# A change to a kernel

A Trainium2 kernel in raw Bass. Each change is traced through the code before it is run; then its result is given, and at the end why.

## The inputs

The reference program's inputs, by name, type and shape:

~~~text
x: float32 [8, 256, 512]
ctx_512: float32 [8, 256, 128]
L0_ffn_w_gate: float32 [2048, 512]
L0_ffn_w_up: float32 [2048, 512]
L0_ffn_w_down: float32 [512, 2048]
~~~

## The kernel

This version passes the check below. Parts that the changes do not touch are left out, as marked.

~~~python
from contextlib import ExitStack
import numpy as np
import concourse.bass as bass
from concourse import mybir
F32, BF16, F8, U32 = mybir.dt.float32, mybir.dt.bfloat16, mybir.dt.float8e4, mybir.dt.uint32
ALU, ACT, AX = mybir.AluOpType, mybir.ActivationFunctionType, mybir.AxisListType
P = 128
B, S, E = 8, 256, 512
NC = S // P
CTX = 128
D = 16
H, KV = E // D, CTX // D
G = H // KV
HH = H // 2
I = 2048
EC, IC = E // P, I // P
IB = 512
NB = I // IB
Q_TERMS, K_TERMS = (0, 0, 0, 1, 1, 2), (0, 1, 2, 0, 1, 0)
KROWS = D * len(Q_TERMS)
MROWS = KROWS + 3
QW = E + CTX
Q_GROUPS = ((0, 2), (2, 4), (4, 5))
BLK = 32
EPS = 1e-5
EXPONENT = 0x7F800000
MAG = 2.0 ** 22
LAG_STATS = -16
STATS_AHEAD, SOONER = 2, 4
LAG_LN = -15
LAG_QT = -14
LAG_LOW = -3
LAG_HIGH = 2
LAG_NEG = 4
LAG_M = 4
LAG_EXP = 6
LAG_PV = LAG_EXP + 1
LAG_OT = (LAG_EXP + 5, LAG_EXP + 9)
LAG_LN2 = LAG_EXP + 10
LAG_HT = LAG_LN2 + 2
LAG_FFN = LAG_LN2 + 3
LAG_DOWN = LAG_FFN + 2
STEPS = B * KV
DELAYS = (6, 5)
FIRST = LAG_STATS + DELAYS[0]
LAST = STEPS + LAG_DOWN + 2
LONE = STEPS + LAG_EXP
NORM = {"y": 0, "max": 0, "y8": 1, "yq": 1, "h": 2}
LATE_NORM = ({"y": LONE + 2, "max": LONE + 2, "y8": LONE + 2, "yq": LONE + 3, "h": LONE + 4},
             {"y": LONE + 4, "max": LONE + 5, "y8": LONE + 5, "yq": LONE + 6, "h": LONE + 7})
W_STEPS = range(FIRST, FIRST + 24)
LATE = 2
DOWN_SCALE = -32.0
def build(nc, x, ctx, w_gate, w_up, w_down, out):
    stack = ExitStack()
    with stack:
        def sb(name, shape, dt):
            return stack.enter_context(nc.sbuf_tensor(name, shape, dt))
        def ps(name, shape, dt=F32):
            return stack.enter_context(nc.psum_tensor(name, shape, dt))
        def sem(name):
            return stack.enter_context(nc.semaphore(name))
        wT = sb("wT", [P, 3, EC * I], BF16)
        xr = sb("xr", [P, B, NC, E], F32)
        qT = [sb(f"qT{i}", [MROWS, H, S], BF16) for i in range(2)]
        kT = [sb(f"kT{i}", [MROWS, KV, S], BF16) for i in range(3)]
        pt = [sb(f"pt{i}", [P, NC, G * S], F32) for i in range(2)]
        oT = sb("oT", [P, KV, S], F32)
# ... lines 69 to 93 left out
        NBK = E // BLK
        y_max, y_exp, y_inv = (sb(n, [P, NBK], F32) for n in ("y_max", "y_exp", "y_inv"))
        u_max, u_inv = (sb(n, [P, IB // BLK], F32) for n in ("u_max", "u_inv"))
        u_exp = [sb(f"u_exp{i}", [P, IB // BLK], F32) for i in range(2)]
        def part(first, words, dt):
            v = ffn[:, first:first + words]
            return v if dt == F32 else v.bitcast(dt)
# ... lines 101 to 103 left out
        u = [part(first, IB, F32) for first in (2048, 0)]
        u8, u8c, y8, y8c = (part(first, 128, F8) for first in (2816, 2944, 5120, 5248))
        uq, yq = (part(first, 256, BF16) for first in (3328, 5376))
        hT = part(5632, 512, BF16).rearrange("p (t c i) -> p t c i", t=2, c=EC)
        uT = part(4096, 512, BF16).rearrange("p (t c i) -> p t c i", t=2, c=IB // P)
        CH = 1024
        NCHUNK = 3 * I * E // (P * CH)
        WPER = NCHUNK // 3
        WB = CH // BLK
# ... lines 113 to 120 left out
        scores_ps = [ps(f"scores{i}", [P, 2 * S]) for i in range(3)]
# ... lines 122 to 124 left out
        wabs = ps("wabs", [P, CH])
# ... lines 126 to 129 left out
        q_scratch = nc.dram_tensor("q_scratch", [B, 3, QW, S], BF16).ap()
# ... lines 131 to 184 left out
        l2_shift = sem("l2_shift")
        l2_done = sem("l2_done")
        y_maxed = sem("y_maxed")
        y_exped = sem("y_exped")
        y_inved = sem("y_inved")
        y8_done = sem("y8_done")
        y8c_done = sem("y8c_done")
        yq_done = sem("yq_done")
        h_transposed = sem("h_transposed")
        gate_ready = sem("gate_ready")
        up_ready = sem("up_ready")
        th_done = sem("th_done")
        gth_done = sem("gth_done")
        u_done = sem("u_done")
        u_maxed = sem("u_maxed")
        u_exped = sem("u_exped")
        u_inved = sem("u_inved")
        u_kept = sem("u_kept")
        u8_done = sem("u8_done")
        u8c_done = sem("u8c_done")
        uq_done = sem("uq_done")
        u_transposed = sem("u_transposed")
        down_done = sem("down_done")
        down_copied = sem("down_copied")
        out_done = sem("out_done")
        out_stored = sem("out_stored")
        abank_read = sem("abank_read")
        o_copied = sem("o_copied")
        fbank_read = sem("fbank_read")
        w_loaded = [sem(f"w_loaded{i}") for i in range(3)]
        weights = (w_gate, w_up, w_down)
        def chunk_source(n):
            w, k = weights[n // WPER], n % WPER
            if n < 2 * WPER:
                return w[k * 256:(k + 1) * 256, :].rearrange("(r p) h -> p r h", p=P)
            return w[k // 2 * P:k // 2 * P + P, k % 2 * CH:k % 2 * CH + CH].rearrange("p (r h) -> p r h", r=2)
        def stage(s, lag):
            k = s - lag
            return k if 0 <= k < STEPS else None
        def batch(s, lag):
            k = s - lag
            return k // KV if 0 <= k < STEPS and k % KV == 0 else None
        def early(s, lag):
            for b, delay in enumerate(DELAYS):
                if s == lag + KV * b + delay:
                    return b
            b = batch(s, lag)
            return None if b is None or b < len(DELAYS) else b
        def first_stats(s):
            b = early(s + STATS_AHEAD, LAG_STATS)
            if b is not None and b >= SOONER:
                return b
            b = early(s, LAG_STATS)
            return b if b is not None and b < SOONER else None
        def half_batch(s, lag):
            k = s - lag
            return k // 4 if 0 <= k < STEPS and k % 4 == 0 else None
        def q_group(s):
            for b in range(B):
                for group in range(3):
                    if b < len(DELAYS) and s == LAG_QT + KV * b + DELAYS[b] + group:
                        return 3 * b + group
                    if b >= len(DELAYS) and s == LAG_QT + KV * b + (0, 3, 4)[group]:
                        return 3 * b + group
            return None
        def tile(s, lag):
            k = s - lag
            return k // NB if 0 <= k < STEPS and k % NB == 0 else None
        def norm(s, phase):
            for c in range(NC):
                if s == LATE_NORM[c][phase]:
                    return NC * (B - 1) + c
            t = tile(s, LAG_LN2 + NORM[phase])
            return None if t is None or t >= NC * (B - 1) else t
        def second_stats(s):
            if s == LONE + 1:
                return B - 1
            b = batch(s, LAG_LN2)
            return None if b == B - 1 else b
        def chunk(s, lag):
            return W_STEPS.index(s - lag) if s - lag in W_STEPS else None
        def extra_uses(s):
            i = q_group(s)
            if i is not None:
                q = ("q", i)
            else:
                q = None
            i = half_batch(s, LAG_M)
            if i is not None:
                return [q, ("m", i)]
            if q is not None:
                return [q, None]
            for half in range(2):
                b = batch(s, LAG_OT[half])
                if half == 1:
                    b = B - 1 if s == LONE else None if b == B - 1 else b
                if b is not None:
                    return [("o", 4 * b + 2 * half + c) for c in range(NC)]
            return [None, None]
        def in_q(s):
            uses, g = extra_uses(s), stage(s, LAG_PV)
            return g is not None and uses[0] is not None and uses[0][0] == "q" and pv_early(g)
        def values_last(s):
            return in_q(s) or stage(s, 0) is None
        def pv_early(g):
            return g + LAG_PV <= W_STEPS[-1] + 2
        s_bank, s_before, in_bank = {}, {}, {}
        for s in range(FIRST, LAST):
            for n in range(4):
                for kind, g in (("exp", stage(s, LAG_EXP)), ("max", stage(s, 0))):
                    if g is not None:
                        unit = (kind, 4 * g + n)
                        i = len(s_bank) % len(scores_ps)
                        s_bank[unit], s_before[unit], in_bank[i] = scores_ps[i], in_bank.get(i), unit
        a_order, f_order = [], []
        for s in range(FIRST, LAST):
            extra = extra_uses(s)
            g = stage(s, LAG_PV)
            a_order += [extra[0], ("pv", g) if g is not None and pv_early(g) else None, extra[1]]
            uh = [("u", stage(s, LAG_DOWN)), ("h", norm(s, "h"))]
            f_order += uh if s < LONE else uh[::-1]
        a_order = [use for use in a_order if use]
        f_order = [use for use in f_order if use[1] is not None]
        EARLY = sum(use[0] == "pv" for use in a_order)
# ... lines 309 to 312 left out
        def _(sp):
            sp.dma_start(xr[:, 0], x[0].rearrange("(c p) e -> p c e", p=P)).then_inc(x_loaded[0], 16)
            sp.dma_start(qc[:, :, E:QW], ctx[0].rearrange("(c p) e -> p c e", p=P)).then_inc(ctx_loaded, 16)
            for s in range(FIRST, LAST):
                b = early(s, LAG_STATS + 1)
                if b is not None and b + 1 < B:
                    if b + 1 == B - LATE:
                        sp.wait_ge(w_norm, NCHUNK)
                        sp.wait_ge(w_max, NCHUNK)
                    sp.dma_start(xr[:, b + 1], x[b + 1].rearrange("(c p) e -> p c e", p=P)).then_inc(x_loaded[b + 1], 16)
                i = q_group(s - 1)
                if i is not None and i % 3 == 2:
                    b = i // 3
                    sp.wait_ge(abank_read, a_read["q", 3 * b + 2])
                    sp.dma_start(q_scratch[b].rearrange("t (c r) s -> r (t c) s", r=P),
                                 qTs[:, :, :, :].rearrange("r t c s -> r (t c) s")).then_inc(q_stored, 16)
                b = 0 if q_group(s - 1) == 2 else batch(s, LAG_LOW) or None
                if b is not None:
                    sp.wait_ge(q_stored, 16 * (b + 1))
                    if b >= 1:
                        sp.wait_ge(qT_low, 192 * b)
                    if b >= 2:
                        sp.wait_ge(sexp_ready, 4 * (KV * (b - 2) + 4))
                        sp.wait_ge(smax_ready, 4 * (KV * (b - 2) + 4))
                    for t in range(6):
                        rows = slice(D * t, D * t + D)
                        qsrc = q_scratch[b, Q_TERMS[t], 0:E, :].rearrange("(h d) s -> d h s", d=D)
                        ksrc = q_scratch[b, K_TERMS[t], E:QW, :].rearrange("(h d) s -> d h s", d=D)
                        sp.dma_start(qT[b % 2][rows, 0:16, :], qsrc[:, 0:16, :]).then_inc(qT_low, 16)
                        sp.dma_start(kT[b % 3][rows, :, :], ksrc).then_inc(qT_low, 16)
                b = batch(s, LAG_HIGH)
                if b is not None:
                    if b >= 1:
                        sp.wait_ge(qT_high, 96 * b)
                    if b >= 2:
                        sp.wait_ge(sexp_ready, 4 * KV * (b - 1))
                    for t in range(6):
                        rows = slice(D * t, D * t + D)
                        qsrc = q_scratch[b, Q_TERMS[t], 0:E, :].rearrange("(h d) s -> d h s", d=D)
                        sp.dma_start(qT[b % 2][rows, 16:32, :], qsrc[:, 16:32, :]).then_inc(qT_high, 16)
                i = half_batch(s, LAG_M)
                if i is not None:
                    b, h = i // 2, i % 2 * HH
                    sp.wait_ge(abank_read, a_read["m", i])
                    for t in range(3):
                        sp.dma_start(qT[b % 2][KROWS + t:KROWS + t + 1, h:h + HH, :], mT[t * HH:t * HH + HH, :]).then_inc(m_loaded, 16)
                v = stage(s, LAG_DOWN + 1)
                if v is not None and v % NB == NB - 1:
                    t = v // NB
                    sp.wait_ge(out_done, t + 1)
                    sp.dma_start(out[t // NC, (t % NC) * P:(t % NC + 1) * P, :], xr[:, t // NC, t % NC]).then_inc(out_stored, 16)
            sp.wait_ge(out_stored, 16 * B * NC)
        @block.gpsimd
        def _(pool):
# ... lines 367 to 380 left out
            def blocks(t):
                return t.rearrange("p (n o) -> p n o", o=BLK)
            def spread(t):
                n = t.shape[-1]
                return t.rearrange("p (n o) -> p n o", o=1).broadcast_to([P, n, BLK])
            def scale_u(s):
                v = stage(s, LAG_FFN + 1)
                if v is not None:
                    pool.wait_ge(u_inved, v + 1)
                    pool.wait_ge(u8c_done, v)
                    gp.tensor_tensor(blocks(u8), blocks(u[v % 2]), spread(u_inv[:, :]), ALU.mult, saturate=False).then_inc(u8_done, 1)
            def scale_y(s):
                t = norm(s, "y8")
                if t is not None:
                    pool.wait_ge(y_inved, t + 1)
                    pool.wait_ge(y8c_done, t)
                    gp.tensor_tensor(blocks(y8), blocks(y), spread(y_inv[:, :]), ALU.mult, saturate=False).then_inc(y8_done, 1)
            def second_scale(s):
                b = second_stats(s)
                if b is not None:
                    pool.wait_ge(l2_aggr, NC * (b + 1))
                    gp.tensor_scalar(veps2[:, :], meanvar2[:, :, 1], EPS, None, ALU.add).then_inc(l2_veps, 1)
                    pool.wait_ge(l2_veps, b + 1)
                    pool.wait_ge(l2_done, NC * b)
                    gp.tensor_tensor(rstd2[:, :], veps2[:, :], neghalf[:, :], ALU.pow).then_inc(l2_rstd, 1)
                    pool.wait_ge(l2_rstd, b + 1)
                    for c in range(NC):
                        gp.tensor_scalar(shift2[:, c:c + 1], meanvar2[:, c, 0:1], -1.0, rstd2[:, c:c + 1], ALU.mult, ALU.mult).then_inc(l2_shift, 1)
            def restore_u(s):
                v = stage(s, LAG_FFN + 1)
                if v is not None:
                    pool.wait_ge(u8c_done, v + 1)
                    pool.wait_ge(u_transposed, v)
                    gp.tensor_tensor(blocks(uq), blocks(u8c), spread(u_exp[v % 2][:, :]), ALU.mult).then_inc(uq_done, 1)
            def restore_y(s):
                t = norm(s, "yq")
                if t is not None:
                    pool.wait_ge(y8c_done, t + 1)
                    pool.wait_ge(h_transposed, t)
                    gp.tensor_tensor(blocks(yq), blocks(y8c), spread(y_exp[:, :]), ALU.mult).then_inc(yq_done, 1)
            def add_down(v):
                if v is not None and v % NB == NB - 1 and v < STEPS - 1:
                    pool.wait_ge(down_copied, v // NB + 1)
                    xt = xr[:, v // NB // NC, v // NB % NC]
                    gp.tensor_tensor(xt, xt, res[:, :], ALU.add).then_inc(out_done, 1)
            def add_heads(use):
                if use and use[0] == "o":
                    i = use[1]
                    b, half, c = i // 4, i // 2 % 2, i % 2
                    pool.wait_ge(abank_read, a_read["o", i])
                    xh = xr[:, b, c, half * 256:half * 256 + 256]
                    gp.tensor_tensor(xh, xh, att[:, c].rearrange("p h d -> p (h d)"), ALU.add).then_inc(x1_done, 1)
            for s in range(FIRST, LONE):
# ... lines 434 to 443 left out
                    pool.wait_ge(n_two, b + 1)
                    gp.tensor_tensor(ns[:, :, 2, :], nres[:, :, :], ns[:, :, 1, :], ALU.subtract).then_inc(n_three, 1)
                scale_u(s)
                scale_y(s)
                n = chunk(s, 0)
                if n is not None:
                    pool.wait_ge(w_loaded[n % 3], 16 * (n // 3 + 1))
                    pool.wait_ge(w_inv, n + 1)
                    if n >= 2:
                        pool.wait_ge(w_sum, n - 1)
                    gp.tensor_tensor(blocks(wy[n % 2]), blocks(wnat[n % 3]), spread(winv[n % 2][:, :]), ALU.mult).then_inc(w_norm, 1)
                n = chunk(s, 2)
                if n is not None:
                    pool.wait_ge(w_clipped, n + 1)
                    gp.tensor_tensor(blocks(wq[n % 3]), blocks(wq[n % 3]), spread(wexp[n % 3][:, :]), ALU.mult).then_inc(w_scaledback, 1)
                second_scale(s)
                restore_u(s)
                restore_y(s)
                add_down(stage(s, LAG_DOWN + 1))
                b = first_stats(s)
                if b is not None:
                    pool.wait_ge(ln_aggr, 2 * (b + 1))
                    gp.tensor_scalar(veps[:, :], meanvar[:, :, 1], EPS, None, ALU.add).then_inc(ln_veps, 1)
                    pool.wait_ge(ln_veps, b + 1)
                    pool.wait_ge(ln_done, 2 * b)
                    gp.tensor_tensor(rstd[:, :], veps[:, :], neghalf[:, :], ALU.pow).then_inc(ln_rstd, 1)
                    pool.wait_ge(ln_rstd, b + 1)
                    for c in range(NC):
                        gp.tensor_scalar(shift[:, c:c + 1], meanvar[:, c, 0:1], -1.0, rstd[:, c:c + 1], ALU.mult, ALU.mult).then_inc(ln_shift, 1)
                for use in extra_uses(s):
                    add_heads(use)
            for s in range(LONE, LAST):
                uses = extra_uses(s)
                scale_u(s)
                add_heads(uses[0])
                restore_u(s)
                add_heads(uses[1])
                restore_y(s)
                scale_y(s)
                second_scale(s)
                if s > LONE:
                    add_down(stage(s, LAG_DOWN + 2))
        @block.scalar
        def _(act):
            sc = nc.scalar
            wg = wT[:, :, :].rearrange("p w (c i) -> p w c i", c=EC)
            wd = wT[:, 2, :].rearrange("p (c o) -> p c o", c=IC)
            def load_weights(n):
                act.dma_start(wnat[n % 3].rearrange("p (r h) -> p r h", r=2), chunk_source(n)).then_inc(w_loaded[n % 3], 16)
            def exps(s, n):
                g = stage(s, LAG_EXP)
                if g is None:
                    return
                if n == 0 and g >= 2:
                    act.wait_ge(pv_done, g - 1)
                tc, hp = n // 2, n % 2
                act.wait_ge(sexp_ready, 4 * g + n + 1)
                sc.activation(pt[g % 2][:, tc, hp * 512:hp * 512 + 512], s_bank["exp", 4 * g + n][:, :], ACT.Exp,
                              scale=float(D) ** -0.5).then_inc(exp_done, 1)
            def q_term(use, term):
                if not use or use[0] != "q":
                    return
                b, (first, last) = use[1] // 3, Q_GROUPS[use[1] % 3]
                if term == 0 and first == 0:
                    act.wait_ge(q_stored, 16 * b)
                act.wait_ge((q_transposed, q_less_one, q_less_two)[term], use[1] + 1)
                sc.activation(qTs[:, term, first:last, :].rearrange("p q s -> p (q s)"), abank[:, 0:(last - first) * S],
                              ACT.Copy).then_inc((q_one, q_two, abank_read)[term], 1)
                if term == 2 and last == QW // P and b + 1 < B:
                    act.wait_ge(q_transposed, 3 * (b + 1))
                    act.wait_ge(va_set, NC * (b + 1))
                    act.dma_start(qc[:, :, E:QW], ctx[b + 1].rearrange("(c p) e -> p c e", p=P)).then_inc(ctx_loaded, 16)
            def attended(s):
                g = stage(s, LAG_PV)
                if g is not None:
                    act.wait_ge(pv_done, g + 1)
                    if g >= KV:
                        act.wait_ge(o_transposed, 4 * (g // KV - 1) + 2 * (g % KV // 4) + 2)
                    if pv_early(g):
                        sc.activation(oT[:, g % KV, :], abank[:, 0:S], ACT.Copy).then_inc(abank_read, 1)
                    else:
                        sc.activation(oT[:, g % KV, :], obank, ACT.Copy).then_inc(o_copied, 1)
            def extra(use):
                if use and use[0] == "m":
                    act.wait_ge(m_transposed, use[1] + 1)
                    act.wait_ge(m_loaded, 48 * use[1])
                    sc.activation(mT[:, :], abank_bf[0:3 * HH, 0:S], ACT.Copy).then_inc(abank_read, 1)
            def copy_down(s):
                v = stage(s, LAG_DOWN + 1)
                if v is not None and v % NB == NB - 1 and v < STEPS - 1:
                    act.wait_ge(down_done, v + 1)
                    act.wait_ge(out_done, v // NB)
                    sc.activation(res[:, :], down_ps, ACT.Copy, scale=DOWN_SCALE).then_inc(down_copied, 1)
            def tanh_gate(s):
                v = stage(s, LAG_FFN)
                if v is not None:
                    act.wait_ge(gate_ready, v + 1)
                    act.wait_ge(gth_done, v)
                    sc.activation(th, gate_ps[:, :], ACT.Tanh, scale=-2.0).then_inc(th_done, 1)
            def silu_gate(s):
                v = stage(s, LAG_FFN)
                if v is not None:
                    act.wait_ge(gate_ready, v + 1)
                    act.wait_ge(gth_done, v)
                    act.wait_ge(u_done, v - 1)
                    sc.activation((gth, th)[v % 2], gate_ps[:, :], ACT.Silu, scale=-4.0).then_inc(gth_done, 1)
            def copy_u(s):
                v = stage(s, LAG_DOWN)
                if v is not None:
                    act.wait_ge(u_transposed, v + 1)
                    if norm(s, "h") is not None:
                        act.wait_ge(h_transposed, norm(s, "h") + 1)
                    if v >= 2:
                        act.wait_ge(down_done, v - 1)
                    sc.activation(uT[:, v % 2].rearrange("p c i -> p (c i)"), fbank_bf[:, 0:IB], ACT.Copy).then_inc(fbank_read, 1)
            def copy_h(s):
                t = norm(s, "h")
                if t is not None:
                    act.wait_ge(h_transposed, t + 1)
                    if t >= 2:
                        act.wait_ge(up_ready, NB * (t - 1))
                    sc.activation(hT[:, t % 2].rearrange("p c i -> p (c i)"), hbank_bf[:, 0:E], ACT.Copy).then_inc(fbank_read, 1)
            def normalise(s):
                t = norm(s, "y")
                if t is not None:
                    act.wait_ge(l2_shift, t + 1)
                    act.wait_ge(y8_done, t)
                    sc.activation(y, xr[:, t // NC, t % NC], ACT.Identity, bias=shift2[:, t % NC:t % NC + 1],
                                  scale=rstd2[:, t % NC:t % NC + 1]).then_inc(l2_done, 1)
# ... lines 573 to 575 left out
            for i in range(3):
                sc.activation(kT[i][KROWS:MROWS, :, :].rearrange("p h s -> p (h s)"),
                              ident[KROWS:MROWS, 0:1].broadcast_to([MROWS - KROWS, KV * S]),
                              ACT.Copy, scale=0.0, bias=1.0).then_inc(k_ones, 1)
            for s in range(FIRST, LONE):
                uses = extra_uses(s)
                n = chunk(s, 1)
# ... lines 583 to 592 left out
                tanh_gate(s)
                extra(uses[0])
                q_term(uses[0], 0)
                exps(s, 1)
# ... lines 597 to 614 left out
                exps(s, 3)
                m_copy = half_batch(s, LAG_M) is not None and uses[0] is None
                if m_copy:
                    extra(uses[1])
                if values_last(s) and not in_q(s):
                    attended(s)
                normalise(s)
                if in_q(s):
                    attended(s)
                else:
                    q_term(uses[0], 2)
                if not m_copy:
                    extra(uses[1])
                b = early(s, LAG_LN)
                if b is not None:
                    act.wait_ge(ln_shift, 2 * (b + 1))
                    act.wait_ge(q_transposed, 3 * b)
                    for c in range(NC):
                        sc.activation(qc[:, c, 0:E], xr[:, b, c], ACT.Identity, bias=shift[:, c:c + 1],
                                      scale=rstd[:, c:c + 1]).then_inc(ln_done, 1)
                    act.wait_ge(ctx_loaded, 16 * (b + 1))
                    act.wait_ge(va_one, 1)
                    if b >= 4:
                        act.wait_ge(pv_done, KV * (b - 3))
                    for c in range(NC):
                        sc.activation(va[:, b % 4, c, :, 0:D], qc[:, c, E:QW].rearrange("p (h d) -> p h d", d=D),
                                      ACT.Copy).then_inc(va_set, 1)
            for s in range(LONE, LAST):
                attended(s)
                silu_gate(s)
                copy_h(s)
                copy_u(s)
                copy_down(s)
                normalise(s)
        @block.vector
        def _(dve):
            ve = nc.vector
            def block_max(out_, in_):
                return ve.tensor_reduce(out_, in_.rearrange("p (n o) -> p n o", o=BLK), AX.X, ALU.max,
                                        apply_absolute_value=True)
            def exponent(out_, in_):
                return ve.tensor_scalar(out_.bitcast(U32), in_.bitcast(U32), EXPONENT, None, ALU.bitwise_and)
            def inverse(out_, in_, power):
                return ve.tensor_scalar(out_.bitcast(U32), in_.bitcast(U32), -1.0, float((254 - power) << 23),
                                        ALU.mult, ALU.add)
            def row_max(s, n):
                g = stage(s, 0)
                if g is None:
                    return
                b, hp, c = g // KV, n // 2, n % 2
                if n == 0 and g % 4 == 0 and b >= 2:
                    dve.wait_ge(n_res, 2 * (b - 2) + g % KV // 4 + 1)
                dve.wait_ge(smax_ready, 4 * g + n + 1)
                h = G * (g % KV) + 2 * hp
                scores = s_bank["max", 4 * g + n][:, :].rearrange("p (h s) -> p h s", h=2)
                ve.tensor_reduce(nm[:, b % 2, c, h:h + 2], scores, AX.X, ALU.max, negate=True).then_inc(max_done, 1)
            def normalise_heads(use):
                if not use or use[0] != "o":
                    return
                i = use[1]
                ot = abank[:, :].rearrange("p (h d) -> p h d", d=32)
                dve.wait_ge(o_transposed, i + 1)
                ve.reciprocal(rden[:, :], ot[:, :, D]).then_inc(den_done, 1)
                dve.wait_ge(den_done, i + 1)
                if i >= 2:
                    dve.wait_ge(x1_done, i - 1)
                ve.tensor_tensor(att[:, i % 2], ot[:, :, 0:D],
                                 rden[:, :].rearrange("p (h o) -> p h o", o=1).broadcast_to([P, 16, D]),
                                 ALU.mult).then_inc(abank_read, 1)
            def weights_max(s):
                n = chunk(s, 0)
                if n is not None:
                    dve.wait_ge(w_loaded[n % 3], 16 * (n // 3 + 1))
                    block_max(wmax[:, :], wnat[n % 3]).then_inc(w_max, 1)
            def weights_exponent(s):
                n = chunk(s, 0)
                if n is not None:
                    dve.wait_ge(w_max, n + 1)
                    if n >= 3:
                        dve.wait_ge(w_scaledback, n - 2)
                    exponent(wexp[n % 3][:, :], wmax[:, :]).then_inc(w_exp, 1)
            def weights_inverse(s):
                n = chunk(s, 0)
                if n is not None:
                    dve.wait_ge(w_exp, n + 1)
                    if n >= 2:
                        dve.wait_ge(w_norm, n - 1)
                    inverse(winv[n % 2][:, :], wexp[n % 3][:, :], -2).then_inc(w_inv, 1)
            def weights_add(s):
                n = chunk(s, 1)
                if n is not None:
                    dve.wait_ge(w_abs, n + 1)
                    if n >= 1:
                        dve.wait_ge(w_rounded, n)
                    ve.scalar_tensor_tensor(wsum, wabs[:, :], 1.5 * MAG, wy[n % 2], ALU.max, ALU.add).then_inc(w_sum, 1)
            def weights_round(s):
                n = chunk(s, 1)
                if n is not None:
                    dve.wait_ge(w_sum, n + 1)
                    if n >= 3:
                        dve.wait_ge(w_transposed, n - 2)
                    ve.scalar_tensor_tensor(wq[n % 3], wabs[:, :], 1.5 * MAG, wsum, ALU.max, ALU.subtract).then_inc(w_rounded, 1)
            def weights_clip(s):
                n = chunk(s, 2)
                if n is not None:
                    dve.wait_ge(w_rounded, n + 1)
                    ve.tensor_scalar(wq[n % 3], wq[n % 3], 6.0, -6.0, ALU.min, ALU.max).then_inc(w_clipped, 1)
            def clip_u(s):
                v = stage(s, LAG_FFN + 1)
                if v is not None:
                    dve.wait_ge(u8_done, v + 1)
                    dve.wait_ge(uq_done, v)
                    ve.tensor_scalar(u8c, u8, 7.5 / 64, -7.5 / 64, ALU.min, ALU.max, saturate=False).then_inc(u8c_done, 1)
            late_max, late_exp = scores_ps[0][:, 0:IB // BLK], scores_ps[0][:, IB // BLK:2 * IB // BLK]
            def max_u(s):
                vb = stage(s, LAG_FFN + 1)
                if vb is not None:
                    dve.wait_ge(u_done, vb + 1)
                    block_max(late_max if s >= LONE else u_max[:, :], u[vb % 2]).then_inc(u_maxed, 1)
            def exponent_u(s):
                vb = stage(s, LAG_FFN + 1)
                if vb is not None:
                    dve.wait_ge(u_maxed, vb + 1)
                    if vb >= 2:
                        dve.wait_ge(uq_done, vb - 1)
                    exponent(u_exp[vb % 2][:, :], u_max[:, :]).then_inc(u_exped, 1)
            def scales_u(s):
                vb = stage(s, LAG_FFN + 1)
                if vb is not None:
                    dve.wait_ge(u_maxed, vb + 1)
                    exponent(late_exp, late_max).then_inc(u_exped, 1)
                    dve.wait_ge(u_exped, vb + 1)
                    dve.wait_ge(u8_done, vb)
                    inverse(u_inv[:, :], late_exp, 4).then_inc(u_inved, 1)
                    dve.wait_ge(uq_done, vb - 1)
                    exponent(u_exp[vb % 2][:, :], late_max).then_inc(u_kept, 1)
            def inverse_u(s):
                vb = stage(s, LAG_FFN + 1)
                if vb is not None:
                    dve.wait_ge(u_exped, vb + 1)
                    dve.wait_ge(u8_done, vb)
                    inverse(u_inv[:, :], u_exp[vb % 2][:, :], 4).then_inc(u_inved, 1)
            def second_stats_rows(s):
                bs = second_stats(s)
                if bs is not None:
                    dve.wait_ge(x1_done, 4 * bs + 4)
                    dve.wait_ge(l2_aggr, NC * bs)
                    for c in range(NC):
                        ve.bn_stats(stats2[:, c], xr[:, bs, c]).then_inc(l2_stats, 1)
            def second_aggregate(s):
                bs = second_stats(s)
                if bs is not None:
                    dve.wait_ge(l2_veps, bs)
                    dve.wait_ge(l2_shift, NC * bs)
                    for c in range(NC):
                        dve.wait_ge(l2_stats, NC * bs + c + 1)
                        ve.bn_aggr(meanvar2[:, c], stats2[:, c]).then_inc(l2_aggr, 1)
            def multiply_gate(s):
                vg = stage(s, LAG_FFN)
                if vg is not None:
                    dve.wait_ge(th_done, vg + 1)
                    dve.wait_ge(u_done, vg)
                    ve.scalar_tensor_tensor(gth, th, 1.0, gate_ps[:, :], ALU.add, ALU.mult).then_inc(gth_done, 1)
            def multiply_up(s):
                vg = stage(s, LAG_FFN)
                if vg is not None:
                    dve.wait_ge(up_ready, vg + 1)
                    dve.wait_ge(gth_done, vg + 1)
                    if vg >= 2:
                        dve.wait_ge(u8_done, vg - 1)
                        dve.wait_ge(u_maxed, vg - 1)
                    ve.tensor_tensor(u[vg % 2], gth, up_ps[:, :], ALU.mult).then_inc(u_done, 1)
            def multiply_silu(s):
                vg = stage(s, LAG_FFN)
                if vg is not None:
                    dve.wait_ge(up_ready, vg + 1)
                    dve.wait_ge(gth_done, vg + 1)
                    dve.wait_ge(u8_done, vg - 1)
                    dve.wait_ge(u_maxed, vg - 1)
                    ve.scalar_tensor_tensor(u[vg % 2], (gth, th)[vg % 2], -0.5, up_ps[:, :], ALU.mult, ALU.mult).then_inc(u_done, 1)
            def clip_y(s):
                t1 = norm(s, "yq")
                if t1 is not None:
                    dve.wait_ge(y8_done, t1 + 1)
                    dve.wait_ge(yq_done, t1)
                    ve.tensor_scalar(y8c, y8, 7.5 / 64, -7.5 / 64, ALU.min, ALU.max, saturate=False).then_inc(y8c_done, 1)
            for s in range(FIRST, LONE):
                uses = extra_uses(s)
# ... lines 803 to 808 left out
                max_u(s)
                normalise_heads(uses[0])
                exponent_u(s)
                second_stats_rows(s)
# ... lines 813 to 815 left out
                multiply_gate(s)
                beside_y = norm(s, "yq") is not None and stage(s, 0) is not None
                if not beside_y:
                    clip_u(s)
# ... lines 820 to 829 left out
                weights_round(s)
                normalise_heads(uses[1])
                b = first_stats(s)
                if b is not None:
# ... lines 834 to 838 left out
                if t is not None:
                    dve.wait_ge(l2_done, t + 1)
                    block_max(y_max[:, :], y).then_inc(y_maxed, 1)
                    dve.wait_ge(y_maxed, t + 1)
                    dve.wait_ge(yq_done, t)
                    exponent(y_exp[:, :], y_max[:, :]).then_inc(y_exped, 1)
                if b is not None:
                    for c in range(NC):
                        dve.wait_ge(ln_stats, 2 * b + c + 1)
                        dve.wait_ge(ln_veps, b)
                        dve.wait_ge(ln_done, 2 * b)
                        ve.bn_aggr(meanvar[:, c], stats[:, c]).then_inc(ln_aggr, 1)
                if t is not None:
                    dve.wait_ge(y_exped, t + 1)
                    inverse(y_inv[:, :], y_exp[:, :], 4).then_inc(y_inved, 1)
            dve.wait_ge(exp_done, 4 * STEPS)
            for s in range(LONE, LAST):
                uses = extra_uses(s)
                v = stage(s, LAG_DOWN + 1)
                if v == STEPS - 1:
                    dve.wait_ge(down_done, v + 1)
                    ve.scalar_tensor_tensor(xr[:, v // NB // NC, v // NB % NC], down_ps, DOWN_SCALE,
                                            xr[:, v // NB // NC, v // NB % NC], ALU.mult, ALU.add).then_inc(out_done, 1)
                max_u(s)
                normalise_heads(uses[0])
                scales_u(s)
                clip_y(s)
                multiply_silu(s)
                normalise_heads(uses[1])
                clip_u(s)
                second_stats_rows(s)
                second_aggregate(s)
                t = norm(s, "max")
                if t is not None:
                    dve.wait_ge(l2_done, t + 1)
                    block_max(y_max[:, :], y).then_inc(y_maxed, 1)
                    dve.wait_ge(y_maxed, t + 1)
                    dve.wait_ge(yq_done, t)
                    exponent(y_exp[:, :], y_max[:, :]).then_inc(y_exped, 1)
                    dve.wait_ge(y_exped, t + 1)
                    inverse(y_inv[:, :], y_exp[:, :], 4).then_inc(y_inved, 1)
        @block.tensor
        def _(pe):
            te = nc.tensor
            pe.wait_ge(id_one, 1)
            pe.wait_ge(idf_one, 1)
            def max_scores(s, n):
                g = stage(s, 0)
                if g is None:
                    return
                b, kv, hp, c = g // KV, g % KV, n // 2, n % 2
                if n == 0 and kv == 0:
                    pe.wait_ge(qT_low, 192 * (b + 1))
                if n == 0 and kv == 4:
                    pe.wait_ge(qT_high, 96 * (b + 1))
                kind, before = s_before["max", 4 * g + n] or (None, 0)
                if kind == "max":
                    pe.wait_ge(max_done, before + 1)
                if kind == "exp":
                    pe.wait_ge(exp_done, before + 1)
                for j in range(2):
                    last = te.matmul(s_bank["max", 4 * g + n][:, j * S:j * S + S], qT[b % 2][0:KROWS, G * kv + 2 * hp + j, c * P:c * P + P],
                                     kT[b % 3][0:KROWS, kv, :], start=True, stop=True)
                last.then_inc(smax_ready, 1)
            def exp_scores(s, n):
# ... lines 904 to 906 left out
                b, kv, tc, hp = g // KV, g % KV, n // 2, n % 2
                if n == 0 and g == 0:
                    pe.wait_ge(k_ones, 3)
                if n == 0 and kv % 4 == 0:
                    pe.wait_ge(m_loaded, 48 * (g // 4 + 1))
                kind, before = s_before["exp", 4 * g + n] or (None, 0)
                if kind == "max":
                    pe.wait_ge(max_done, before + 1)
                if kind == "exp":
                    pe.wait_ge(exp_done, before + 1)
                h = G * kv + 2 * hp
                te.matmul(s_bank["exp", 4 * g + n][:, :], kT[b % 3][0:MROWS, kv, tc * P:tc * P + P],
                          qT[b % 2][0:MROWS, h:h + 2, :].rearrange("p h s -> p (h s)"), start=True, stop=True).then_inc(sexp_ready, 1)
            def extra(use):
                if not use:
                    return
                kind, i = use
                if kind == "q":
                    b, (first, end) = i // 3, Q_GROUPS[i % 3]
                    pe.wait_ge(ln_done, 2 * (b + 1))
                    pe.wait_ge(ctx_loaded, 16 * (b + 1))
                    pe.wait_ge(abank_read, a_read[use] - 1)
                    for q in range(first, end):
                        for c in range(NC):
                            at = (q - first) * S + c * P
                            last = te.matmul(abank[:, at:at + P], qc[:, c, q * P:q * P + P], identf[:, :], is_transpose=True,
                                             start=(at == 0), stop=(q == end - 1 and c == NC - 1))
                    last.then_inc(q_transposed, 1)
                if kind == "m":
                    pe.wait_ge(n_three, i + 1)
                    pe.wait_ge(abank_read, a_read[use] - 1)
                    for c in range(NC):
                        last = te.transpose(abank_bf[0:3 * HH, c * P:c * P + P], ns[:, c].rearrange("p t h -> p (t h)"), ident[:, :])
                    last.then_inc(m_transposed, 1)
                if kind == "o":
                    b, half, c = i // 4, i // 2 % 2, i % 2
                    pe.wait_ge(abank_read, a_read[use] - 1)
                    g = KV * b + 4 * half + 3
                    if not pv_early(g):
                        pe.wait_ge(o_copied, g + 1 - EARLY)
                    for j in range(4):
                        last = te.transpose(abank[:, j * P:j * P + P], oT[:, 4 * half + j, c * P:c * P + P], identf[:, :])
                    last.then_inc(o_transposed, 1)
            def q_less(use, term):
                if not use or use[0] != "q":
                    return
                first, end = Q_GROUPS[use[1] % 3]
                pe.wait_ge(minus_one, 1)
                pe.wait_ge((q_one, q_two)[term], use[1] + 1)
                te.matmul(abank[:, 0:(end - first) * S], minus[:, :], qTs[:, term, first:end, :].rearrange("p q s -> p (q s)"),
                          start=False, stop=True, skip_group_check=True).then_inc((q_less_one, q_less_two)[term], 1)
            def values(s):
                g = stage(s, LAG_PV)
                if g is not None:
# ... lines 961 to 964 left out
                    else:
                        pe.wait_ge(fbank_read, f_before(s + 1 if s < LONE else s))
                    if g == EARLY:
                        pe.wait_ge(w_rounded, NCHUNK)
# ... lines 969 to 975 left out
                    last.then_inc(pv_done, 1)
            def f_before(s):
                return sum(stage(r, LAG_DOWN) is not None for r in range(FIRST, s)) + sum(norm(r, "h") is not None for r in range(FIRST, s))
            def late_values(s):
                return max(0, (STEPS if s >= LONE else s - LAG_PV) - EARLY)
            def gate(s):
                vf = stage(s, LAG_FFN)
                if vf is not None:
                    t, col = vf // NB, vf % NB * IB
                    if vf == 0:
                        pe.wait_ge(w_placed, NCHUNK)
                    pe.wait_ge(fbank_read, f_read["h", t])
                    pe.wait_ge(gth_done, vf)
                    for c in range(EC):
                        last = te.matmul(gate_ps[:, :], hT[:, t % 2, c, :], wT[:, 0, c * I + col:c * I + col + IB],
                                         start=(c == 0), stop=(c == EC - 1))
                    last.then_inc(gate_ready, 1)
            def u_transposes(s):
                vd = stage(s, LAG_DOWN)
                if vd is not None:
                    pe.wait_ge(uq_done, vd + 1)
                    pe.wait_ge(fbank_read, f_before(s))
                    pe.wait_ge(o_copied, late_values(s))
                    for j in range(IB // P):
                        last = te.transpose(fbank_bf[:, j * P:(j + 1) * P], uq[:, j * P:(j + 1) * P], ident[:, :])
                    last.then_inc(u_transposed, 1)
            def h_transposes(s):
                tn = norm(s, "h")
                if tn is not None:
                    pe.wait_ge(yq_done, tn + 1)
                    pe.wait_ge(fbank_read, f_before(s))
                    pe.wait_ge(o_copied, late_values(s))
                    if tn == 0:
                        pe.wait_ge(w_rounded, NCHUNK)
                    for j in range(EC):
                        last = te.transpose(hbank_bf[:, j * P:j * P + P], yq[:, j * P:j * P + P], ident[:, :])
                    last.then_inc(h_transposed, 1)
            def up(s):
                vf = stage(s, LAG_FFN)
                if vf is not None:
                    pe.wait_ge(u_done, vf)
                    t, col = vf // NB, vf % NB * IB
                    for c in range(EC):
                        last = te.matmul(up_ps[:, :], hT[:, t % 2, c, :], wT[:, 1, c * I + col:c * I + col + IB],
                                         start=(c == 0), stop=(c == EC - 1))
                    last.then_inc(up_ready, 1)
            def down(s):
                v = stage(s, LAG_DOWN)
                if v is not None:
                    blk = v % NB
                    pe.wait_ge(fbank_read, f_read["u", v])
                    if blk == 0:
                        pe.wait_ge(down_copied, v // NB)
                    for j in range(IB // P):
                        c = blk * (IB // P) + j
                        last = te.matmul(down_ps, uT[:, v % 2, j, :], wT[:, 2, c * E:c * E + E],
                                         start=(c == 0), stop=(c == IC - 1))
                    last.then_inc(down_done, 1)
            for s in range(FIRST, LONE):
                uses = extra_uses(s)
                exp_scores(s, 0)
                max_scores(s, 0)
                gate(s)
                extra(uses[0])
                exp_scores(s, 1)
                max_scores(s, 1)
                u_transposes(s)
                if stage(s, 0) is not None:
                    h_transposes(s)
                up(s)
                if stage(s, 0) is None:
                    h_transposes(s)
                q_less(uses[0], 0)
                exp_scores(s, 2)
# ... lines 1050 to 1056 left out
                if not in_q(s):
                    q_less(uses[0], 1)
                m_first = half_batch(s, LAG_M) is not None and uses[0] is None
                if m_first:
                    extra(uses[1])
                if values_last(s) and not in_q(s):
                    values(s)
                down(s)
                if in_q(s):
                    values(s)
                if not m_first:
                    extra(uses[1])
                n = chunk(s, 3)
                if n is not None:
                    pe.wait_ge(w_scaledback, n + 1)
                    if n >= 2:
                        pe.wait_ge(w_placed, n - 1)
                    for j in range(CH // P):
                        last = te.transpose(wbank[n % 2][:, j * P:(j + 1) * P], wq[n % 3][:, j * P:j * P + P], ident[:, :])
                    last.then_inc(w_transposed, 1)
            for s in range(LONE, LAST):
                uses = extra_uses(s)
                values(s)
                gate(s)
                extra(uses[0])
                if s == LONE:
                    u_transposes(s)
                    h_transposes(s)
                up(s)
                extra(uses[1])
                if s > LONE:
                    if stage(s, LAG_DOWN) is not None:
                        down(s - 1)
                    u_transposes(s)
                    h_transposes(s)
                if stage(s, LAG_DOWN) == STEPS - 1:
                    down(s)
_INS = ["x", "ctx_512", "L0_ffn_w_gate", "L0_ffn_w_up", "L0_ffn_w_down"]
def kernel(**inputs):
    import concourse.bacc as bacc
    from concourse.bass_utils import run_bass_kernel_spmd
    nc = bacc.Bacc("TRN2", target_bir_lowering=False, num_devices=1)
    arrays, args = {}, []
    for name in _INS:
        a = np.ascontiguousarray(inputs[name])
        arrays[f"in_{name}"] = a
        args.append(nc.dram_tensor(f"in_{name}", a.shape, mybir.dt.from_np(a.dtype), kind="ExternalInput").ap())
    args.append(nc.dram_tensor("out_0", (B, S, E), F32, kind="ExternalOutput").ap())
    build(nc, *args)
    r = run_bass_kernel_spmd(nc, [arrays], core_ids=[0])
    return r.results[0]["out_0"]
~~~

## The check

Each version is built for the chip and then run in the instruction-level simulator with its race detector on. The run must end, and the outputs must be finite and agree with the reference within bounds. A version can fail by a data race, a semaphore race, a deadlock, NaN or inf, wrong values, a read of memory that it has not written, or a refusal by the build. The simulator fills memory that was never written with NaN and refuses most reads of bytes that still belong to an earlier tile.

## Change 1, to the kernel above

~~~diff
--- before.py
+++ after.py
@@ -47,7 +47,7 @@
 LONE = STEPS + LAG_EXP
 NORM = {"y": 0, "max": 0, "y8": 1, "yq": 1, "h": 2}
 LATE_NORM = ({"y": LONE + 2, "max": LONE + 2, "y8": LONE + 2, "yq": LONE + 3, "h": LONE + 4},
-             {"y": LONE + 4, "max": LONE + 5, "y8": LONE + 5, "yq": LONE + 6, "h": LONE + 7})
+             {"y": LONE + 4, "max": LONE + 4, "y8": LONE + 4, "yq": LONE + 5, "h": LONE + 6})
 W_STEPS = range(FIRST, FIRST + 24)
 LATE = 2
 DOWN_SCALE = -32.0
@@ -200,6 +200,7 @@
         u_exped = sem("u_exped")
         u_inved = sem("u_inved")
         u_kept = sem("u_kept")
+        y_kept = sem("y_kept")
         u8_done = sem("u8_done")
         u8c_done = sem("u8c_done")
         uq_done = sem("uq_done")
@@ -257,7 +258,7 @@
             t = tile(s, LAG_LN2 + NORM[phase])
             return None if t is None or t >= NC * (B - 1) else t
         def second_stats(s):
-            if s == LONE + 1:
+            if s == LONE:
                 return B - 1
             b = batch(s, LAG_LN2)
             return None if b == B - 1 else b
@@ -459,7 +460,8 @@
                 second_scale(s)
                 restore_u(s)
                 restore_y(s)
-                add_down(stage(s, LAG_DOWN + 1))
+                if s < LONE - 1:
+                    add_down(stage(s, LAG_DOWN + 1))
                 b = first_stats(s)
                 if b is not None:
                     pool.wait_ge(ln_aggr, 2 * (b + 1))
@@ -474,15 +476,14 @@
                     add_heads(use)
             for s in range(LONE, LAST):
                 uses = extra_uses(s)
+                add_heads(uses[0])
                 scale_u(s)
-                add_heads(uses[0])
-                restore_u(s)
                 add_heads(uses[1])
                 restore_y(s)
+                restore_u(s)
                 scale_y(s)
                 second_scale(s)
-                if s > LONE:
-                    add_down(stage(s, LAG_DOWN + 2))
+                add_down(stage(s, LAG_DOWN + 2))
         @block.scalar
         def _(act):
             sc = nc.scalar
@@ -551,7 +552,7 @@
                 v = stage(s, LAG_DOWN)
                 if v is not None:
                     act.wait_ge(u_transposed, v + 1)
-                    if norm(s, "h") is not None:
+                    if norm(s, "h") is not None and s <= LONE:
                         act.wait_ge(h_transposed, norm(s, "h") + 1)
                     if v >= 2:
                         act.wait_ge(down_done, v - 1)
@@ -642,10 +643,13 @@
             for s in range(LONE, LAST):
                 attended(s)
                 silu_gate(s)
+                if s < LONE + 4:
+                    normalise(s)
                 copy_h(s)
                 copy_u(s)
+                if s >= LONE + 4:
+                    normalise(s)
                 copy_down(s)
-                normalise(s)
         @block.vector
         def _(dve):
             ve = nc.vector
@@ -726,6 +730,7 @@
                     dve.wait_ge(uq_done, v)
                     ve.tensor_scalar(u8c, u8, 7.5 / 64, -7.5 / 64, ALU.min, ALU.max, saturate=False).then_inc(u8c_done, 1)
             late_max, late_exp = scores_ps[0][:, 0:IB // BLK], scores_ps[0][:, IB // BLK:2 * IB // BLK]
+            late_ymax, late_yexp = scores_ps[0][:, 32:32 + NBK], scores_ps[0][:, 64:64 + NBK]
             def max_u(s):
                 vb = stage(s, LAG_FFN + 1)
                 if vb is not None:
@@ -862,21 +867,22 @@
                 max_u(s)
                 normalise_heads(uses[0])
                 scales_u(s)
+                normalise_heads(uses[1])
+                multiply_silu(s)
                 clip_y(s)
-                multiply_silu(s)
-                normalise_heads(uses[1])
                 clip_u(s)
                 second_stats_rows(s)
                 second_aggregate(s)
                 t = norm(s, "max")
                 if t is not None:
                     dve.wait_ge(l2_done, t + 1)
-                    block_max(y_max[:, :], y).then_inc(y_maxed, 1)
+                    block_max(late_ymax, y).then_inc(y_maxed, 1)
                     dve.wait_ge(y_maxed, t + 1)
+                    exponent(late_yexp, late_ymax).then_inc(y_exped, 1)
+                    dve.wait_ge(y_exped, t + 1)
+                    inverse(y_inv[:, :], late_yexp, 4).then_inc(y_inved, 1)
                     dve.wait_ge(yq_done, t)
-                    exponent(y_exp[:, :], y_max[:, :]).then_inc(y_exped, 1)
-                    dve.wait_ge(y_exped, t + 1)
-                    inverse(y_inv[:, :], y_exp[:, :], 4).then_inc(y_inved, 1)
+                    exponent(y_exp[:, :], late_ymax).then_inc(y_kept, 1)
         @block.tensor
         def _(pe):
             te = nc.tensor
@@ -994,7 +1000,7 @@
                 vd = stage(s, LAG_DOWN)
                 if vd is not None:
                     pe.wait_ge(uq_done, vd + 1)
-                    pe.wait_ge(fbank_read, f_before(s))
+                    pe.wait_ge(fbank_read, f_before(s) + (s > LONE and norm(s, "h") is not None))
                     pe.wait_ge(o_copied, late_values(s))
                     for j in range(IB // P):
                         last = te.transpose(fbank_bf[:, j * P:(j + 1) * P], uq[:, j * P:(j + 1) * P], ident[:, :])
@@ -1082,13 +1088,13 @@
                 if s == LONE:
                     u_transposes(s)
                     h_transposes(s)
+                extra(uses[1])
                 up(s)
-                extra(uses[1])
                 if s > LONE:
                     if stage(s, LAG_DOWN) is not None:
                         down(s - 1)
+                    h_transposes(s)
                     u_transposes(s)
-                    h_transposes(s)
                 if stage(s, LAG_DOWN) == STEPS - 1:
                     down(s)
 _INS = ["x", "ctx_512", "L0_ffn_w_gate", "L0_ffn_w_up", "L0_ffn_w_down"]
~~~

### Trace

1. Hunks in order.
- `LATE_NORM[1]`: tile 15's phases become y/max/y8 at LONE+4, yq at +5, h at +6.
- New semaphore `y_kept`.
- `second_stats` gives batch 7 at LONE, not LONE+1.
- Pool: first loop skips `add_down` at LONE-1; late loop reorders `add_heads`, `restore_y`, `restore_u`, and calls `add_down` at LONE too.
- `copy_u`: waits `h_transposed` only for s <= LONE.
- Scalar late loop: `normalise` moved, before the copies for s < LONE+4, after them later.
- Vector: `late_ymax`, `late_yexp` in `scores_ps[0]` columns 32:48 and 64:80; `multiply_silu` and `clip_y` move; the late y block uses PSUM and a trailing `y_kept` write.
- `u_transposes`: wait raised by one when s > LONE has an h.
- Tensor late loop: `extra(uses[1])` before `up`; h before u transposes after LONE.

2. Numbers. STEPS = 64, LONE = 70, LAST = 87, LAG_PV = 7, LAG_LN2 = 16, LAG_FFN = 19, LAG_DOWN = 21. Tile 13: y at 68, yq at 69, h at 70. Tile 14: y/max/y8 at 72, yq 73, h 74. Tile 15: 74, 75, 76. Gate for tile 14 begins with vf = 56 at s=75, tile 15 with vf = 60 at s=79; both follow their copy_h steps, 74 and 76.

3. Does moving `add_down` lose or repeat a tile? At s=69 `stage(69, 22)` = 47, and 47 % 4 = 3, so that call is skipped. At s=70 `stage(70, 23)` = 47, so it runs once there. It waits `down_copied` 12, given by `copy_down` of v=47 at s=69. The next `copy_down`, v=51 at s=73, waits `out_done` 12, which Pool gives at 70. Tensor's `down` of v=48 waits `down_copied` 12 and not `out_done`, so nothing turns in a circle. No tile is lost.

4. Batch 7 statistics at s=70. Rows need `x1_done` 32. Uses at s=70 are ("o",30) and ("o",31).
Tensor at 70: values(g=63), gate(51), o30, u_transposes(49), h_transposes(13), o31, up(51).
Vector at 70: max_u(50), heads 30, scales_u(50), heads 31, silu(51), clip_u(50), rows, aggregate.
Pool at 70: add 30, scale_u(50), add 31, restore_u(50), second_scale, add_down(47).
o31 waits `abank_read` from heads 30, which Vector reaches after only max_u(50), whose `u_done` 51 came at 69. u_transposes(49) needs `uq_done` 50, Pool at 69. h_transposes(13) needs `yq_done` 14, also 69. scales_u(50) needs `u8_done` 50 and `uq_done` 49. Pool's scale_u(50) needs `u_inved` 51 from scales_u. restore_u(50) needs clip_u(50) and u_transposes(49). up(51) follows o31, and silu(51) follows heads 31, so the two new orders agree. All waits reach a producer that comes earlier in this chain.

5. Do the moved statistics overwrite something in use? `stats2` is guarded by `l2_aggr` 14, `meanvar2` by `l2_shift` 14, and `rstd2`, `shift2` by `wait_ge(l2_done, NC * b)` = 14, which includes normalise(13) from s=68. The first loop never reaches s=70, and batch 7 at its ordinary step 72 returns None, so the count is right.

6. Scalar order. s=72: silu_gate(53), normalise(14), then copies. normalise(14) waits `l2_shift` 15 (Pool, 70) and `y8_done` 14 (Pool, 69). s=74: silu_gate(55), copy_h(14), copy_u(53), normalise(15). copy_h needs `h_transposed` 15 from Tensor at 74, after up(55) and the down of v=52. h_transposes(14) needs `yq_done` 15 from Pool at 73. copy_u needs u_transposes(53), with `uq_done` 54 from Pool at 73, and `down_done` 52, from the down of v=51 issued at 73. Vector at 74 does silu(55) and clip_u(54) before the max that waits `l2_done` 16. Pool's scale_y(15) follows restore_u(54), which needs only clip_u(54) and `u_transposed` 54. Every edge points backwards; no cycle.

7. The shared F bank: can Scalar read while Tensor writes? The code lines that place `fbank_bf` and `hbank_bf` are left out, so one bank is assumed. At 70 `copy_u` still waits `h_transposed`, and copy_h waits it first. At 74, h_transposes waits `f_before(74)`, every earlier copy. u_transposes waits one more: the next `fbank_read` increment is copy_h(14), since Scalar issues copy_h before copy_u. So Tensor writes u only after copy_h has completed, and copy_u waits `u_transposed`. At 75 the wait is `f_before(75)`, both copies counted. `f_order` puts h before u for s >= LONE, matching. The dropped `h_transposed` wait is implied by `u_transposed`. s=76 repeats this with tile 15; copy_h(15) waits `up_ready` 56, given at s=74, so `hT[1]` is free.

8. New PSUM columns. `scores_ps[0]` has 512 fp32 columns; 0:16 and 16:32 are the u scratch, 32:48 and 64:80 are free, with NBK = 16. Could another engine still use the bank? Tensor's score writes end in the first loop and `dve.wait_ge(exp_done, 4 * STEPS)` stands before the late loop; the max readers are Vector itself. The writes are 4-byte, and each instruction has at most one PSUM tensor input, as the Trainium skill's PSUM page requires. Read after write goes through `y_maxed` and `y_exped`, both waited.

9. `inverse(y_inv…)` now precedes the `yq_done` wait. Can scale_y(t-1) still be reading `y_inv`? Vector waited `l2_done` t+1, and that normalise waited `y8_done` t, so scale_y(t-1) had finished. `y_exp` is written after `yq_done` t, so restore_y(t-1) is done.

10. Nobody waits `y_kept`; is `y_exp` ready for restore_y(14) at 73? restore_y waits `y8c_done` 15 from clip_y, which Vector issues at 73 after the exponent at 72. The Trainium skill's Vector page says that the next operation starts only once the pipe has emptied, apart from instructions that are not held, and its PSUM page that the queue is strict FIFO. Between the two stand max_u, scales_u with its semaphore waits, and multiply_silu, so clip_y's increment cannot precede the completion. The next block_max over `late_ymax` comes two steps after its last read, behind many waited Vector instructions. This closes.

11. Pool order at 73: scale_u(53), restore_y(14), restore_u(53). restore_y needs clip_y(14), which follows silu(54); silu(54) needs up(54), which needs `u_done` 54 from s=72. Tensor reaches up(54) after u_transposes(51) at 72, needing Pool's s=71. At 75, restore_y(15) also needs `h_transposed` 15, Tensor at 74. `yq` and `y8c` keep their `h_transposed` and `yq_done` guards. All satisfied.

12. Weighing. The riskiest new access is restore_y's read of `y_exp` behind the unwaited `y_kept`, closed by `pool.wait_ge(y8c_done, t + 1)` on a later Vector instruction. Second is the F bank, closed by the raised `fbank_read` wait. No fault is found; the forecast is that the version passes, the remaining risk lying in omitted lines and unseen buffer placement.

Verdict before the run: it passes the check (chance of passing: 86 in 100).

### Result

The version passed the check. It also gave the right result on a Trainium2 chip.

## Why change 1 passed

A near version failed with a data race:

~~~text
PsumBankConflict: PSUM bank conflict (core 0): PE WRITE(wabs) and the earlier Activation READ(wabs) both use PSUM bank 7, partitions 0-31, and nothing orders them: the earlier instruction is Activation instruction #674 and engine PE is only synchronized with Activation instructions through #672.
Prior Instruction I-3055 : ACT Activation wait:S[up_ready]>=52 out=[dt.bfloat16@ffn_set+11264:[[12288, 128], [1, 512]]] in=[dt.bfloat16@wabs_set+1024:[[2048, 128], [1, 512]], 0, 1, 0] func=ActivationFunctionType.Copy  update:S[fbank_read]++1
[cut]
~~~

From that version to this one:

~~~diff
--- before.py
+++ after.py
@@ -553,5 +553,5 @@
                 if v is not None:
                     act.wait_ge(u_transposed, v + 1)
-                    if norm(s, "h") is not None:
+                    if norm(s, "h") is not None and s <= LONE:
                         act.wait_ge(h_transposed, norm(s, "h") + 1)
                     if v >= 2:
@@ -1001,5 +1001,5 @@
                 if vd is not None:
                     pe.wait_ge(uq_done, vd + 1)
-                    pe.wait_ge(fbank_read, f_before(s))
+                    pe.wait_ge(fbank_read, f_before(s) + (s > LONE and norm(s, "h") is not None))
                     pe.wait_ge(o_copied, late_values(s))
                     for j in range(IB // P):
~~~

The place that could most easily break is s=74. After LONE, Tensor now runs `h_transposes(s)` before `u_transposes(s)`, while Scalar still runs `copy_h(s)` before `copy_u(s)`. Scalar may therefore read h while Tensor writes u.

The line that holds it is `pe.wait_ge(fbank_read, f_before(s) + (s > LONE and norm(s, "h") is not None))`. At s=74 `f_before` counts 53 u copies (v 0 to 52) and 14 h copies, so 67; the added one makes 68. The next `fbank_read` increment is that of copy_h(14), since `copy_u` follows it on the same engine.

The near version waited only for `f_before(s)`. Its message names the earlier instruction: an Activation copy waiting `up_ready` >= 52, which is 4 * (14 - 1), hence copy_h(14). Tensor's write in bank 7 is not named; likely it is u_transposes(53).

In the earlier passing kernel u was transposed before h, and `copy_h` waited `h_transposed`, so both sets of writes preceded the read.

The deciding rule is the Trainium skill's PSUM page: two engines must not access one bank and quadrant at once, even at different addresses. The message reports the breach.

The trace in hindsight. Step 7 decided it: "Tensor writes u only after copy_h has completed" is the very order that the near version lacked. That step also said "one bank is assumed", because the placement of `fbank_bf` and `hbank_bf` is left out; the message supports the assumption, putting the read by `copy_h` and the Tensor write both in bank 7.

Step 10 rests on inference: it takes the exponent write to `y_exp` as complete because later Vector instructions intervene and signal. The simulator pass accepts that order but does not establish the chip rule; the chip run gave the right result. Step 8 leans on partly left-out `exp_scores` for the end of the score writes.

To carry over. When a change swaps the order of two writes on one engine into a shared PSUM bank, check that the second write waits for the other engine's read of the first, or that the read waits for both writes, and count that wait by hand.
